# A change to a kernel

A Trainium2 kernel in raw Bass. Each change is traced through the code before it is run; then its result is given, and at the end why.

## The inputs

The reference program's inputs, by name, type and shape:

~~~text
L0_attn_x: float32 [4, 1024, 128]
L0_attn_w_q: float32 [128, 128]
L0_attn_w_k: float32 [128, 32]
L0_attn_w_v: float32 [128, 32]
L0_attn_w_o: float32 [128, 128]
L0_ffn_W_r: float32 [128, 128]
L0_ffn_W_k: float32 [128, 128]
L0_ffn_W_v: float32 [128, 128]
L0_ffn_mu_r: float32 [128]
L0_ffn_mu_k: float32 [128]
L1_attn_W_in: float32 [128, 128]
L1_attn_b_in: float32 [128]
L1_attn_log_A: float32 [128]
L1_attn_B_vec: float32 [128]
L1_attn_C: float32 [128, 128]
L1_attn_D: float32 [128]
L1_ffn_gate_w: float32 [8, 128]
L1_ffn_expert_gate: float32 [8, 352, 128]
L1_ffn_expert_up: float32 [8, 352, 128]
L1_ffn_expert_down: float32 [8, 128, 352]
L1_ffn_shared_gate: float32 [352, 128]
L1_ffn_shared_up: float32 [352, 128]
L1_ffn_shared_down: float32 [128, 352]
~~~

## The kernel

This version passes the check below. Parts that the changes do not touch are left out, as marked.

~~~python
from contextlib import ExitStack
import numpy as np
import concourse.bass as bass
# ... lines 4 to 9 stand in the diff
ds = bass.ds
P = 128
D = 128
B, T = 4, 1024
NT = B * T // P
TB = T // P
CH = 512
TC = CH // P
EPS = 1e-5
# ... lines 19 to 31 stand in the diff
    return n + 1
def start(sp, sems):
    for sem in sems:
        sp.sem_inc(sem, 1)
class Link:
    def __init__(self, eng, sem, base=0):
        self.eng, self.sem, self.base, self.n = eng, sem, base, 0
    def __call__(self, ins):
        ins.then_inc(self.sem, 1)
        self.n += 1
        self.eng.wait_ge(self.sem, self.base + self.n)
def sum_up(k, dve, written, count, passed, first, n):
    dve.wait_ge(written, count)
    dve.sem_inc(passed, 1)
    for j in range(n):
        last = dve.bn_stats(k.stats[:, ds(first + j, 1), :].rearrange("p a s -> p (a s)"),
                            k.x[:, ds(first + j, 1), :].rearrange("p a d -> p (a d)"))
    return last
def rstd_stage(k):
    nc = k.nc
    var_ready, root_ready, dve_link = k.sem("var_ready"), k.sem("root_ready"), k.sem("dve_link")
    mean_even, squares_even, mean_odd, squares_odd = (k.stats[:, :, j] for j in (1, 2, 4, 5))
    with nc.Block() as block:
        @block.scalar
        def _(act):
            act.wait_ge(var_ready, 1)
            act.activation(k.root[:, :], k.var[:, :], ACT.Sqrt, bias=k.eps[:, 0:1]).then_inc(root_ready, 1)
        @block.vector
        def _(dve):
            link = Link(dve, dve_link)
            dve.tensor_tensor(k.mean[:, :], mean_even, mean_odd, ALU.add)
            dve.tensor_tensor(k.var[:, :], squares_even, squares_odd, ALU.add)
            link(dve.tensor_tensor(k.root[:, :], mean_even, mean_odd, ALU.subtract))
            dve.tensor_scalar(k.mean[:, :], k.mean[:, :], 0.5, None, ALU.mult)
            link(dve.scalar_tensor_tensor(k.rstd[:, :], k.root[:, :], 0.25, k.root[:, :], ALU.mult, ALU.mult))
            dve.scalar_tensor_tensor(k.var[:, :], k.var[:, :], 1.0 / D, k.rstd[:, :], ALU.mult, ALU.add)\
# ... lines 68 to 73 stand in the diff
    x_in = [k.sem(f"x_in{b}") for b in range(B)]
    weights_in, consts, passed, summed = (k.sem(n) for n in ("weights_in", "consts", "passed", "summed"))
    with nc.Block() as block:
        @block.sync
        def _(sp):
            for b in range(B):
                sp.dma_start(k.x[:, b * TB:(b + 1) * TB, :], x_tiles[:, b * TB:(b + 1) * TB, :]).then_inc(x_in[b], 16)
            for dst, src in weights:
                sp.dma_start(dst, src).then_inc(weights_in, 16)
            sp.wait_ge(weights_in, 16 * len(weights))
        @block.gpsimd
        def _(pool):
            pool.memset(k.ident[:, :], 0.0).then_inc(consts, 1)
            pool.wait_ge(consts, 1)
# ... lines 88 to 96 stand in the diff
                last = sum_up(k, dve, x_in[b], 16, passed, b * TB, TB)
            last.then_inc(summed, 1)
            dve.wait_ge(summed, 1)
def normalise(k, dve, out, tile, n):
    for j in range(n):
        last = dve.tensor_scalar(out[:, j, :], k.x[:, ds(tile + j, 1), :].rearrange("p a d -> p (a d)"),
                                 k.mean[:, ds(tile + j, 1)],
                                 k.rstd[:, ds(tile + j, 1)], ALU.subtract, ALU.mult)
    return last
def turn(k, pe, out, tiles, n):
    for j in range(n):
        last = pe.transpose(out[:, j * P:(j + 1) * P], tiles[:, j, :], k.ident[:, :])
    return last
def token_mix_stage(k, w):
    nc = k.nc
    s = k.sems("xn_ready turned xt_ready mixed key_ready gate_ready value_ready relu_done squared tanh_done "
               "product_done added zeroed")
    (xn_ready, turned, xt_ready, mixed, key_ready, gate_ready, value_ready, relu_done, squared, tanh_done,
     product_done, added, zeroed) = s.values()
    dve_link, passed = k.sem("dve_link"), k.sem("passed")
    with ExitStack() as ctx:
        xn = [k.sb(f"xn{c}", [P, TC, D], ctx=ctx) for c in range(2)]
        xt = k.sb("xt", [P, 1 + T], ctx=ctx)
# ... lines 120 to 126 left out
        turn_ps = [k.ps(f"turn{c}", [P, CH], ctx) for c in range(2)]
        key_ps = [k.ps(f"key{c}", [P, CH], ctx) for c in range(2)]
        gate_ps = [k.ps(f"gate{c}", [P, TC, D], ctx) for c in range(2)]
        value_ps = [k.ps(f"value{c}", [P, TC, D], ctx) for c in range(2)]
        block = ctx.enter_context(nc.Block())
        @block.sync
        def _(sp):
            start(sp, s.values())
        @block.vector
        def _(dve):
# ... lines 137 to 203 left out
H, HKV, HD = 16, 4, 8
G = H // HKV
# ... lines 206 to 214 left out
    inv = (np.float32(1.0) / np.float32(10000.0) ** (np.arange(half, dtype=np.float32) * np.float32(2.0) / np.float32(HD)))
# ... lines 216 to 218 left out
def after(eng, sem, n):
    if not isinstance(n, int) or n > 0:
        eng.wait_ge(sem, nth(n))
# ... lines 222 to 225 left out
    s, dve_link = k.sems(names), k.sem("dve_link")
# ... lines 227 to 230 left out
        xn = [k.sb(f"xn{c}", [P, TC, D], ctx=ctx) for c in range(2)]
        xt = [k.sb(f"xt{c}", [P, CH], ctx=ctx) for c in range(2)]
# ... lines 233 to 238 left out
        turn_ps = k.ps("turn", [P, CH], ctx)
# ... lines 240 to 243 left out
        block = ctx.enter_context(nc.Block())
# ... lines 245 to 267 left out
        def _(pool):
            pool.memset(k.values[:, :, :, :], 0.0).then_inc(s["v_filled"], 1)
            pool.wait_ge(s["v_filled"], nth(1))
            pool.memset(k.values[:, :, :, HD:HD + 1], 1.0).then_inc(s["v_filled"], 1)
            pool.wait_ge(s["v_filled"], nth(2))
# ... lines 273 to 363 left out
        weights = [k.sb(f"weights{j}", [P, G, CH], ctx=ctx) for j in range(2)]
# ... lines 365 to 371 left out
        block = ctx.enter_context(nc.Block())
# ... lines 373 to 469 left out
            def values(i, n, half, kt):
                u = unit(i, n)
                pe.wait_ge(s["exp_done"], nth(u * 64 + half * 32 + kt * 4 + 4))
                if kt == 0:
                    after(pe, s["o_copied"], u * 2 + half)
                for r in range(G):
                    last = pe.matmul(pv_ps[r * 32:(r + 1) * 32, :], v2[n % 2][:, kt, :], weights[kt % 2][:, r, :],
                                     start=(kt == 0), stop=(kt == KT - 1))
                last.then_inc(s["pv_done"], 1)
# ... lines 479 to 577 left out
        def _(act):
            def half_unit(i, n, half, before):
                u = unit(i, n)
                for kt in range(KT):
                    m = half * 8 + kt
                    after(act, s["pv_done"], u * 16 + m - 1)
                    for r in range(G):
                        act.wait_ge(s["st_full"], nth(u * 64 + m * 4 + r + 1))
                        act.activation(weights[kt % 2][:, r, :], st_ps[r % 2][:, :], ACT.Exp, scale=SCALE)\
                           .then_inc(s["exp_done"], 1)
            run(act, half_unit)
def attention_out_stage(k, w):
    nc = k.nc
    s, passed = k.sems("gathered turned at_ready out_ready added"), k.sem("passed")
    with ExitStack() as ctx:
        at_rows = [k.sb(f"rows{c}", [P, TC, D], ctx=ctx) for c in range(2)]
        at_cols = [k.sb(f"cols{c}", [P, CH], ctx=ctx) for c in range(2)]
        turn_ps = [k.ps(f"turn{c}", [P, CH], ctx) for c in range(2)]
        out_ps = [k.ps(f"out{c}", [P, TC, D], ctx) for c in range(2)]
        block = ctx.enter_context(nc.Block())
        @block.sync
        def _(sp):
            start(sp, s.values())
        @block.scalar
        def _(act):
            with act.Fori(0, B) as i:
                for c in range(2):
                    act.wait_ge(s["turned"], nth(i * 2 + c))
                    for g in range(HKV):
                        last = act.activation(at_rows[c][:, :, g * 32:(g + 1) * 32],
                                              k.attended[:, ds(i * HKV + g, 1), c * TC:(c + 1) * TC, :]
                                              .rearrange("p a t v -> p (a t) v"), ACT.Copy)
                    last.then_inc(s["gathered"], 1)
                for c in range(2):
                    act.wait_ge(s["turned"], nth(i * 2 + c + 1))
                    act.wait_ge(s["out_ready"], nth(i * 2 + c))
                    act.activation(at_cols[c][:, :], turn_ps[c][:, :], ACT.Copy).then_inc(s["at_ready"], 1)
        @block.tensor
        def _(pe):
            with pe.Fori(0, B) as i:
                for c in range(2):
                    pe.wait_ge(s["gathered"], nth(i * 2 + c + 1))
                    pe.wait_ge(s["at_ready"], nth(i * 2 + c))
                    turn(k, pe, turn_ps[c], at_rows[c], TC).then_inc(s["turned"], 1)
                for c in range(2):
                    pe.wait_ge(s["at_ready"], nth(i * 2 + c + 1))
                    pe.wait_ge(s["added"], nth(i * 2 + c))
                    for j in range(TC):
                        last = pe.matmul(out_ps[c][:, j, :], at_cols[c][:, j * P:(j + 1) * P], w["o"][:, :],
                                         start=True, stop=True)
                    last.then_inc(s["out_ready"], 1)
        @block.vector
        def _(dve):
            with dve.Fori(0, B) as i:
                for c in range(2):
                    chunk = k.x[:, ds(i * TB + c * TC, TC), :]
                    dve.wait_ge(s["out_ready"], nth(i * 2 + c + 1))
                    dve.tensor_tensor(chunk, out_ps[c][:, :, :], chunk, ALU.add).then_inc(s["added"], 1)
                    sum_up(k, dve, s["added"], nth(i * 2 + c + 1), passed, i * TB + c * TC, TC)
# ... lines 637 to 758 stand in the diff
                    if n:
                        down(n - 1)
                    up(n, 1)
                    up(n, 2)
                down(NS - 1)
# ... lines 764 to 780 stand in the diff
    passed = k.sem("passed")
    with ExitStack() as ctx:
        xn = [k.sb(f"xn{c}", [P, TC, D], ctx=ctx) for c in range(2)]
        xt = [k.sb(f"xt{c}", [P, CH], ctx=ctx) for c in range(2)]
        drive = [k.sb(f"drive{c}", [P, CH], ctx=ctx) for c in range(2)]
        state = [k.sb(f"state{c}", [P, CH], ctx=ctx) for c in range(2)]
        decay, one_decay = k.sb("decay", [P, CH], ctx=ctx), k.sb("one_decay", [P, 1], ctx=ctx)
        skip, bias = k.sb("skip", [P, D], ctx=ctx), k.sb("bias", [P, 1], ctx=ctx)
        turn_ps = [k.ps(f"turn{c}", [P, CH], ctx) for c in range(2)]
        in_ps = [k.ps(f"in{c}", [P, CH], ctx) for c in range(2)]
        out_ps = [k.ps(f"out{c}", [P, TC, D], ctx) for c in range(2)]
        block = ctx.enter_context(nc.Block())
        @block.sync
        def _(sp):
            start(sp, s.values())
        @block.vector
        def _(dve):
            dve.tensor_scalar(skip[:, :], k.ident[:, :], w["skip"][:, 0:1], None, ALU.mult)
            dve.tensor_tensor(bias[:, :], w["b_in"][:, :], w["b_vec"][:, :], ALU.mult)
            dve.memset(decay[:, :], -1.0).then_inc(s["consts"], 1)
            dve.wait_ge(s["consts"], nth(1))
            dve.wait_ge(s["exp_ready"], nth(1))
            dve.tensor_scalar(decay[:, :], decay[:, :], one_decay[:, 0:1], None, ALU.mult).then_inc(s["consts"], 1)
            dve.wait_ge(s["consts"], nth(2))
            with dve.Fori(0, B) as i:
                for c in range(2):
                    dve.wait_ge(s["turned"], nth(i * 2 + c))
                    normalise(k, dve, xn[c], i * TB + c * TC, TC).then_inc(s["xn_ready"], 1)
# ... lines 809 to 815 left out
                for c in range(2):
                    chunk = k.x[:, ds(i * TB + c * TC, TC), :]
                    dve.wait_ge(s["out_ready"], nth(i * 2 + c + 1))
                    dve.tensor_tensor(chunk, out_ps[c][:, :, :], chunk, ALU.add).then_inc(s["added"], 1)
                    sum_up(k, dve, s["added"], nth(i * 2 + c + 1), passed, i * TB + c * TC, TC)
        @block.tensor
        def _(pe):
            pe.wait_ge(s["consts"], nth(2))
            with pe.Fori(0, B) as i:
# ... lines 825 to 828 left out
                for c in range(2):
                    pe.wait_ge(s["xt_ready"], nth(i * 2 + c + 1))
                    pe.wait_ge(s["driven"], nth(i * 2 + c))
                    pe.matmul(in_ps[c][:, :], w["in"][:, :], xt[c][:, :], start=True, stop=True).then_inc(s["input_ready"], 1)
                for c in range(2):
                    pe.wait_ge(s["scanned"], nth(i * 2 + c + 1))
                    pe.wait_ge(s["added"], nth(i * 2 + c))
                    for j in range(TC):
                        pe.matmul(out_ps[c][:, j, :], state[c][:, j * P:(j + 1) * P], w["out"][:, :], start=True, stop=False)
                        last = pe.matmul(out_ps[c][:, j, :], xt[c][:, j * P:(j + 1) * P], skip[:, :], start=False, stop=True)
                    last.then_inc(s["out_ready"], 1)
        @block.scalar
        def _(act):
            act.activation(one_decay[:, :], w["log_a"][:, :], ACT.Exp).then_inc(s["exp_ready"], 1)
            act.wait_ge(s["consts"], nth(2))
            with act.Fori(0, B) as i:
                for c in range(2):
                    act.wait_ge(s["turned"], nth(i * 2 + c + 1))
                    act.wait_ge(s["out_ready"], nth(i * 2))
                    act.activation(xt[c][:, :], turn_ps[c][:, :], ACT.Copy).then_inc(s["xt_ready"], 1)
# ... lines 849 to 853 left out
def store_stage(k, out):
    nc = k.nc
    stored = k.sem("stored")
    out_tiles = out.rearrange("b (t p) d -> p (b t) d", p=P)
    with nc.Block() as block:
        @block.sync
        def _(sp):
            for b in range(B):
                sp.dma_start(out_tiles[:, b * TB:(b + 1) * TB, :], k.x[:, b * TB:(b + 1) * TB, :]).then_inc(stored, 16)
            sp.wait_ge(stored, 16 * B)
WEIGHTS = {
    "mix_r": [P, D], "mix_k": [P, D], "mix_v": [P, D], "mu_r": [P, 1], "mu_k": [P, 1],
# ... lines 866 to 871 stand in the diff
        k = Core(nc, ctx)
# ... lines 873 to 886 stand in the diff
        with ExitStack() as attention:
            k.values, k.attended = (k.sb(n, [P, U, KT, VW], ctx=attention) for n in ("values", "attended"))
# ... lines 889 to 902 stand in the diff
        return v.reshape(D, 1)
    def swap(m, heads):
        return m.reshape(D, heads, 2, HD // 2)[:, :, ::-1].reshape(D, heads * HD)
    def by_feature(experts, shared):
        return np.concatenate([experts, shared[None]]).transpose(2, 0, 1)
    down = np.zeros((E + 1, 3 * P, D), np.float32)
    down[:, :F] = np.concatenate([a["L1_ffn_expert_down"], a["L1_ffn_shared_down"][None]]).transpose(0, 2, 1)
    return {
        "mix_r": a["L0_ffn_W_r"].T, "mix_k": a["L0_ffn_W_k"].T, "mix_v": a["L0_ffn_W_v"].T,
        "mu_r": column(a["L0_ffn_mu_r"]), "mu_k": column(a["L0_ffn_mu_k"]),
        "q": a["L0_attn_w_q"], "q_swap": swap(a["L0_attn_w_q"], H),
        "k": a["L0_attn_w_k"], "k_swap": swap(a["L0_attn_w_k"], HKV),
        "v": a["L0_attn_w_v"], "o": a["L0_attn_w_o"],
        "in": a["L1_attn_W_in"], "out": a["L1_attn_C"],
        "log_a": column(a["L1_attn_log_A"]), "b_in": column(a["L1_attn_b_in"]), "b_vec": column(a["L1_attn_B_vec"]),
        "skip": column(a["L1_attn_D"]), "router": a["L1_ffn_gate_w"].T,
# ... lines 919 to 924 stand in the diff
    from concourse.bass_utils import run_bass_kernel_spmd
    inputs = {n: np.asarray(v) for n, v in inputs.items()}
    nc = bacc.Bacc("TRN2", target_bir_lowering=False, num_devices=1)
    arrays = {"in_x": np.ascontiguousarray(inputs["L0_attn_x"])}
    arrays.update({"in_" + n: np.ascontiguousarray(v) for n, v in lay_out(inputs).items()})
    aps = {n: nc.dram_tensor(n, v.shape, F32, kind="ExternalInput").ap() for n, v in arrays.items()}
# ... lines 931 to 933 left out
~~~

## The check

Each version is built for the chip and then run in the instruction-level simulator with its race detector on. The run must end, and the outputs must be finite and agree with the reference within bounds. A version can fail by a data race, a semaphore race, a deadlock, NaN or inf, wrong values, a read of memory that it has not written, or a refusal by the build. The simulator fills memory that was never written with NaN and refuses most reads of bytes that still belong to an earlier tile.

## Change 1, to the kernel above

~~~diff
--- before.py
+++ after.py
@@ -4,6 +4,7 @@
 from concourse import mybir
 F32 = mybir.dt.float32
 BF16 = mybir.dt.bfloat16
+U32 = mybir.dt.uint32
 ALU = mybir.AluOpType
 ACT = mybir.ActivationFunctionType
 AX = mybir.AxisListType
@@ -19,13 +20,15 @@
 class Core:
     def __init__(self, nc, ctx):
         self.nc, self.ctx = nc, ctx
-        self.stage = ""
+        self.stage, self.used = "", []
     def sb(self, name, shape, dt=F32, ctx=None):
         return (ctx or self.ctx).enter_context(self.nc.sbuf_tensor(self.stage + name, shape, dt))
     def ps(self, name, shape, ctx, dt=F32):
         return ctx.enter_context(self.nc.psum_tensor(self.stage + name, shape, dt))
     def sem(self, name):
-        return self.ctx.enter_context(self.nc.semaphore(self.stage + name))
+        sem = self.nc.alloc_semaphore(name=self.stage + name)
+        self.used.append(sem)
+        return sem
     def sems(self, names):
         return {n: self.sem(n) for n in names.split()}
 def nth(n):
@@ -68,6 +71,17 @@
                .then_inc(var_ready, 1)
             dve.wait_ge(root_ready, 1)
             link(dve.reciprocal(k.rstd[:, :], k.root[:, :]))
+def recycle_stage(k):
+    nc = k.nc
+    numbers = sorted(sem.num for sem in k.used)
+    with nc.Block() as block:
+        @block.sync
+        def _(sp):
+            sp.sem_clear(range(numbers[0], numbers[-1] + 1))
+    assert numbers == list(range(numbers[0], numbers[-1] + 1)), numbers
+    for sem in k.used:
+        nc.release_semaphore(sem)
+    k.used.clear()
 def load_stage(k, x, weights):
     nc = k.nc
     x_tiles = x.rearrange("b (t p) d -> p (b t) d", p=P)
@@ -88,9 +102,7 @@
             pool.affine_select(out=k.ident[:, :], in_=k.ident[:, :], compare_op=ALU.not_equal, fill=1.0,
                                base=0, pattern=[[-1, P]], channel_multiplier=1).then_inc(consts, 1)
             pool.memset(k.eps[:, :], EPS).then_inc(consts, 1)
-            for e in range(E):
-                pool.memset(k.rank[:, :, e:e + 1], float(E - e)).then_inc(consts, 1)
-            pool.wait_ge(consts, 3 + E)
+            pool.wait_ge(consts, 3)
         @block.vector
         def _(dve):
             for b in range(B):
@@ -637,122 +649,208 @@
 E = 8
 F = 352
 HID = [(0, 128), (128, 128), (256, 96)]
-def route(k, dve, link, t, logits, shifted_ready, exp_ready, count):
-    n = logits.shape[1]
-    def wide(ap):
-        return ap.to_broadcast([P, n, E])
-    rank = k.rank[:, 0:n, :]
-    link(dve.reduce_max(t["one"][:, :, :], logits, AX.X))
-    dve.tensor_tensor(t["shifted"][:, :, :], logits, wide(t["one"][:, :, :]), ALU.subtract).then_inc(shifted_ready, 1)
-    dve.wait_ge(exp_ready, nth(count))
-    link(dve.reduce_sum(t["one"][:, :, :], t["prob"][:, :, :], AX.X))
-    link(dve.reciprocal(t["two"][:, :, :], t["one"][:, :, :]))
-    link(dve.tensor_tensor(t["prob"][:, :, :], t["prob"][:, :, :], wide(t["two"][:, :, :]), ALU.mult))
-    def pick(values, top, hot):
-        link(dve.reduce_max(top, values, AX.X))
-        link(dve.tensor_tensor(hot, values, wide(top), ALU.is_equal))
-        link(dve.tensor_tensor(t["shifted"][:, :, :], hot, rank, ALU.mult))
-        link(dve.reduce_max(t["place"][:, :, :], t["shifted"][:, :, :], AX.X))
-        link(dve.tensor_tensor(hot, rank, wide(t["place"][:, :, :]), ALU.is_equal))
-    pick(t["prob"][:, :, :], t["one"][:, :, :], t["hot1"][:, :, :])
-    link(dve.scalar_tensor_tensor(t["rest"][:, :, :], t["hot1"][:, :, :], -2.0, t["prob"][:, :, :], ALU.mult, ALU.add))
-    pick(t["rest"][:, :, :], t["two"][:, :, :], t["hot2"][:, :, :])
-    link(dve.tensor_tensor(t["hot1"][:, :, :], t["hot1"][:, :, :], t["hot2"][:, :, :], ALU.add))
-    link(dve.scalar_tensor_tensor(t["one"][:, :, :], t["one"][:, :, :], 1e-20, t["two"][:, :, :], ALU.add, ALU.add))
-    link(dve.reciprocal(t["two"][:, :, :], t["one"][:, :, :]))
-    link(dve.scalar_tensor_tensor(t["hot1"][:, :, :], t["hot1"][:, :, :], 0.5, t["prob"][:, :, :], ALU.mult, ALU.mult))
-    link(dve.tensor_tensor(t["comb"][:, :, :], t["hot1"][:, :, :], wide(t["two"][:, :, :]), ALU.mult))
-ROUTE_LINKS = 20
-def moe_stage(k, w):
-    nc = k.nc
-    s = k.sems("xn_ready turned xt_ready logits_ready shifted_ready exp_ready gate_ready silu_done hidden_done "
-               "down_done added")
-    passed, dve_link = k.sem("passed"), k.sem("dve_link")
-    EXPERTS = E + 1
+CHOICES = 2
+SLOT_TILES = CHOICES * NT + E
+SLOTS = SLOT_TILES * P
+ROW = D + 2
+NOWHERE = 2 * B * T * CHOICES
+FILL = 9
+def moe_constants():
+    def wide(v):
+        return np.broadcast_to(np.asarray(v, np.float32), (P, *np.shape(v)))
+    token = np.arange(NT)[None, :] * P + np.arange(P)[:, None]
+    return {
+        "rank": wide(np.broadcast_to(E - np.arange(E), (NT, E))),
+        "before": np.triu(np.ones((P, P), np.float32), 1),
+        "ones": np.ones((P, P), np.float32),
+        "runs": wide(np.broadcast_to(np.arange(NT) > 0, (E, NT))),
+        "tile_starts": wide(np.broadcast_to(P * np.arange(NT), (E, NT))),
+        "slot_tile": wide(np.broadcast_to(np.arange(SLOT_TILES)[:, None], (SLOT_TILES, E))),
+        "target": np.stack([token * CHOICES + c for c in range(CHOICES)], 1).astype(np.float32),
+    }
+CONSTANTS = {"rank": [P, NT, E], "before": [P, P], "ones": [P, P], "runs": [P, E, NT], "tile_starts": [P, E, NT],
+             "slot_tile": [P, SLOT_TILES, E], "target": [P, CHOICES, NT]}
+def fill_stage(k, buffers):
+    nc = k.nc
+    filler = k.sb("filler", [P, FILL, ROW])
+    made = k.sem("made")
+    with nc.Block() as block:
+        @block.gpsimd
+        def _(pool):
+            pool.memset(filler[:, :, :], 0.0).then_inc(made, 1)
+            pool.wait_ge(made, 1)
+            pool.memset(filler[:, :, D:D + 1], float(NOWHERE)).then_inc(made, 1)
+        @block.sync
+        def _(sp):
+            sp.wait_ge(made, 2)
+            for buffer in buffers:
+                parts = buffer.rearrange("(p m r) f -> p m (r f)", p=P, r=FILL)
+                for m in range(SLOT_TILES // FILL):
+                    sp.dma_start(parts[:, m, :], filler[:, :, :].rearrange("p r f -> p (r f)")).then_inc(k.filled, 16)
+FILLED = 16 * SLOT_TILES // FILL
+def route_stage(k, w, m):
+    nc = k.nc
+    s = {n: k.sem(n) for n in ("xn_ready turned xt_ready logits_ready copied shifted_ready exp_ready chosen counted "
+                               "dve_link rows_ready").split()}
+    CHUNKS = NT // TC
     with ExitStack() as ctx:
-        xn = [k.sb(f"xn{c}", [P, TC, D], ctx=ctx) for c in range(2)]
-        xt = [k.sb(f"xt{c}", [P, CH], ctx=ctx) for c in range(2)]
+        t = {n: k.sb(n, [P, NT, E], ctx=ctx) for n in "shifted prob rest hot hot1 hot2 place_in".split()}
+        t.update({n: k.sb(n, [P, NT, 1], ctx=ctx) for n in "one two place inv slot1 slot2".split()})
+        totals, up_to, offset, over = (k.sb(n, [P, E, NT], ctx=ctx) for n in ("totals", "up_to", "offset", "over"))
+        tiles, tiles_to, base = (k.sb(n, [P, E, 1], ctx=ctx) for n in ("tiles", "tiles_to", "base"))
+        passed_by, expert = k.sb("passed_by", [P, SLOT_TILES, E], ctx=ctx), k.sb("expert", [P, SLOT_TILES, 1], ctx=ctx)
+        turn_ps = [k.ps(f"turn{c}", [P, CH], ctx) for c in range(2)]
+        logits_ps = k.ps("logits", [P, NT, E], ctx)
+        before_ps, totals_ps = (k.ps(n, [P, NT, E], ctx) for n in ("before_ps", "totals_ps"))
+        block = ctx.enter_context(nc.Block())
+        @block.vector
+        def _(dve):
+            link = Link(dve, s["dve_link"])
+            def wide(ap):
+                return ap.to_broadcast([P, NT, E])
+            for c in range(CHUNKS):
+                for j in range(c * TC, (c + 1) * TC):
+                    last = dve.tensor_scalar(m["rows"][0][:, j, 0:D], k.x[:, j, :], k.mean[:, j:j + 1], k.rstd[:, j:j + 1],
+                                             ALU.subtract, ALU.mult)
+                last.then_inc(s["xn_ready"], 1)
+            dve.wait_ge(s["logits_ready"], 1)
+            link(dve.reduce_max(t["one"][:, :, :], logits_ps[:, :, :], AX.X))
+            dve.tensor_tensor(t["shifted"][:, :, :], logits_ps[:, :, :], wide(t["one"][:, :, :]), ALU.subtract)\
+               .then_inc(s["shifted_ready"], 1)
+            for c in range(CHOICES):
+                dve.tensor_copy(m["rows"][c][:, :, D:D + 1], w["target"][:, c, :].rearrange("p (n a) -> p n a", a=1))
+            dve.wait_ge(s["exp_ready"], 1)
+            link(dve.reduce_sum(t["one"][:, :, :], t["prob"][:, :, :], AX.X))
+            link(dve.reciprocal(t["two"][:, :, :], t["one"][:, :, :]))
+            link(dve.tensor_tensor(t["prob"][:, :, :], t["prob"][:, :, :], wide(t["two"][:, :, :]), ALU.mult))
+            def pick(values, top, hot):
+                link(dve.reduce_max(top, values, AX.X))
+                link(dve.tensor_tensor(hot, values, wide(top), ALU.is_equal))
+                link(dve.tensor_tensor(t["shifted"][:, :, :], hot, w["rank"][:, :, :], ALU.mult))
+                link(dve.reduce_max(t["place"][:, :, :], t["shifted"][:, :, :], AX.X))
+                return dve.tensor_tensor(hot, w["rank"][:, :, :], wide(t["place"][:, :, :]), ALU.is_equal)
+            link(pick(t["prob"][:, :, :], t["one"][:, :, :], t["hot1"][:, :, :]))
+            link(dve.scalar_tensor_tensor(t["rest"][:, :, :], t["hot1"][:, :, :], -2.0, t["prob"][:, :, :], ALU.mult, ALU.add))
+            link(pick(t["rest"][:, :, :], t["two"][:, :, :], t["hot2"][:, :, :]))
+            dve.tensor_tensor(t["hot"][:, :, :], t["hot1"][:, :, :], t["hot2"][:, :, :], ALU.add).then_inc(s["chosen"], 1)
+            link(dve.scalar_tensor_tensor(t["place"][:, :, :], t["one"][:, :, :], 1e-20, t["two"][:, :, :], ALU.add, ALU.add))
+            link(dve.reciprocal(t["inv"][:, :, :], t["place"][:, :, :]))
+            for c, top in enumerate(("one", "two")):
+                dve.scalar_tensor_tensor(m["rows"][c][:, :, D + 1:D + 2], t[top][:, :, :], 0.5, t["inv"][:, :, :],
+                                         ALU.mult, ALU.mult)
+            dve.wait_ge(s["counted"], 1)
+            link(dve.tensor_copy(totals[:, :, :], totals_ps[:, :, :].rearrange("p n e -> p e n")))
+            flat = [a[:, :, :].rearrange("p e n -> p (e n)") for a in (up_to, w["runs"], totals)]
+            link(dve.tensor_tensor_scan(flat[0], flat[1], flat[2], 0.0, ALU.mult, ALU.add))
+            dve.tensor_tensor(offset[:, :, :], up_to[:, :, :], totals[:, :, :], ALU.subtract)
+            link(dve.tensor_tensor(over[:, :, :], up_to[:, :, NT - 1:NT].to_broadcast([P, E, NT]), w["tile_starts"][:, :, :],
+                                   ALU.is_gt))
+            link(dve.reduce_sum(tiles[:, :, :], over[:, :, :], AX.X))
+            link(dve.tensor_tensor_scan(tiles_to[:, :, 0], w["ones"][:, 0:E], tiles[:, :, 0], 0.0, ALU.mult, ALU.add))
+            link(dve.tensor_tensor(base[:, :, :], tiles_to[:, :, :], tiles[:, :, :], ALU.subtract))
+            link(dve.scalar_tensor_tensor(offset[:, :, :], base[:, :, :].to_broadcast([P, E, NT]), float(P), offset[:, :, :],
+                                          ALU.mult, ALU.add))
+            link(dve.tensor_tensor(t["place_in"][:, :, :], before_ps[:, :, :], offset[:, :, :].rearrange("p e n -> p n e"),
+                                   ALU.add))
+            for c, (hot, slot) in enumerate((("hot1", "slot1"), ("hot2", "slot2"))):
+                link(dve.tensor_tensor(t[hot][:, :, :], t[hot][:, :, :], t["place_in"][:, :, :], ALU.mult))
+                link(dve.reduce_sum(t[slot][:, :, :], t[hot][:, :, :], AX.X))
+                dve.tensor_copy(m["slot"][c][:, :], t[slot][:, :, 0]).then_inc(s["rows_ready"], 1)
+            link(dve.tensor_tensor(passed_by[:, :, :], w["slot_tile"][:, :, :],
+                                   tiles_to[:, :, :].rearrange("p e a -> p a e").to_broadcast([P, SLOT_TILES, E]), ALU.is_ge))
+            link(dve.reduce_sum(expert[:, :, :], passed_by[:, :, :], AX.X))
+            dve.tensor_scalar(m["expert"][:, :], expert[:, :, 0], float(E - 1), None, ALU.min).then_inc(s["rows_ready"], 1)
+        @block.tensor
+        def _(pe):
+            def logits(c):
+                pe.wait_ge(s["xt_ready"], c + 1)
+                for j in range(c * TC, (c + 1) * TC):
+                    last = pe.matmul(logits_ps[:, j, :], m["xt"][:, j * P:(j + 1) * P], w["router"][:, :],
+                                     start=True, stop=True)
+                return last
+            for c in range(CHUNKS):
+                pe.wait_ge(s["xn_ready"], c + 1)
+                if c > 1:
+                    pe.wait_ge(s["xt_ready"], c - 1)
+                for j in range(TC):
+                    last = pe.transpose(turn_ps[c % 2][:, j * P:(j + 1) * P], m["rows"][0][:, c * TC + j, 0:D], k.ident[:, :])
+                last.then_inc(s["turned"], 1)
+                if c:
+                    logits(c - 1)
+            logits(CHUNKS - 1).then_inc(s["logits_ready"], 1)
+            pe.wait_ge(s["chosen"], 1)
+            pe.matmul(before_ps[:, :, :], w["before"][:, :], t["hot"][:, :, :], start=True, stop=True)
+            pe.matmul(totals_ps[:, :, :], w["ones"][:, :], t["hot"][:, :, :], start=True, stop=True)\
+              .then_inc(s["counted"], 1)
+        @block.scalar
+        def _(act):
+            for c in range(CHUNKS):
+                act.wait_ge(s["turned"], c + 1)
+                act.activation(m["xt"][:, c * CH:(c + 1) * CH], turn_ps[c % 2][:, :], ACT.Copy).then_inc(s["xt_ready"], 1)
+            act.wait_ge(s["shifted_ready"], 1)
+            act.activation(t["prob"][:, :, :], t["shifted"][:, :, :], ACT.Exp).then_inc(s["exp_ready"], 1)
+            for c in range(CHUNKS):
+                tiles_of = slice(c * TC, (c + 1) * TC)
+                act.activation(m["rows"][1][:, tiles_of, 0:D], m["rows"][0][:, tiles_of, 0:D], ACT.Copy)\
+                   .then_inc(s["copied"], 1)
+def shared_stage(k, w, m, slots, scattered):
+    nc = k.nc
+    s = k.sems("gate_ready silu_done hidden_done down_done added")
+    with ExitStack() as ctx:
         silu = [k.sb(f"silu{j}", [P, CH], ctx=ctx) for j in range(2)]
-        hidden = [[k.sb(f"hidden{j}{m}", [P, CH], ctx=ctx) for m in range(len(HID))] for j in range(2)]
-        t = {n: k.sb(n, [P, TB, E], ctx=ctx) for n in "shifted prob rest hot1 hot2 comb".split()}
-        t.update({n: k.sb(n, [P, TB, 1], ctx=ctx) for n in "one two place".split()})
-        turn_ps = k.ps("turn", [P, CH], ctx)
-        logits_ps = k.ps("logits", [P, TB, E], ctx)
+        hidden = [[k.sb(f"hidden{j}{n}", [P, CH], ctx=ctx) for n in range(len(HID))] for j in range(2)]
         gate_ps = [k.ps(f"gate{j}", [P, CH], ctx) for j in range(2)]
         up_ps = [k.ps(f"up{j}", [P, CH], ctx) for j in range(2)]
         down_ps = [k.ps(f"down{j}", [P, TC, D], ctx) for j in range(2)]
         block = ctx.enter_context(nc.Block())
+        NS, NH = 2, 2 * len(HID)
         @block.sync
         def _(sp):
             start(sp, s.values())
-        STEPS = [(c, e) for c in range(2) for e in range(EXPERTS)]
-        NS, NH = len(STEPS), len(STEPS) * len(HID)
+        @block.gpsimd
+        def _(pool):
+            pool.wait_ge(k.filled, k.fills)
+            for n in range(NT):
+                for c in range(CHOICES):
+                    pool.indirect_dma_start(slots[:, :], bass.IndirectOffsetOnAxis(m["slot"][c][:, n:n + 1], 0),
+                                            m["rows"][c][:, n, :], None).then_inc(scattered, 16)
         @block.vector
         def _(dve):
-            links = ROUTE_LINKS
             with dve.Fori(0, B) as i:
-                link = Link(dve, dve_link, i * links)
-                for c in range(2):
-                    dve.wait_ge(s["turned"], nth(i * 2 + c))
-                    normalise(k, dve, xn[c], i * TB + c * TC, TC).then_inc(s["xn_ready"], 1)
-                dve.wait_ge(s["logits_ready"], nth(i + 1))
-                route(k, dve, link, t, logits_ps[:, :, :], s["shifted_ready"], s["exp_ready"], i + 1)
                 def add(n):
-                    c, e = STEPS[n]
                     dve.wait_ge(s["down_done"], nth(i * NS + n + 1))
-                    if n:
-                        dve.wait_ge(s["added"], nth(i * NS + n))
-                    if e == E:
-                        chunk = k.x[:, ds(i * TB + c * TC, TC), :]
-                        last = dve.scalar_tensor_tensor(chunk, down_ps[n % 2][:, :, :], 0.5, chunk, ALU.mult, ALU.add)
-                    else:
-                        for j in range(TC):
-                            tile = k.x[:, ds(i * TB + c * TC + j, 1), :].rearrange("p a d -> p (a d)")
-                            last = dve.scalar_tensor_tensor(tile, down_ps[n % 2][:, j, :], t["comb"][:, c * TC + j, e:e + 1],
-                                                            tile, ALU.mult, ALU.add)
-                    last.then_inc(s["added"], 1)
+                    chunk = k.x[:, ds(i * TB + n * TC, TC), :]
+                    dve.scalar_tensor_tensor(chunk, down_ps[n][:, :, :], 0.5, chunk, ALU.mult, ALU.add)\
+                       .then_inc(s["added"], 1)
                 for n in range(NS):
-                    for m, (_, width) in enumerate(HID):
-                        q = n * len(HID) + m
+                    for h, (_, width) in enumerate(HID):
+                        q = n * len(HID) + h
                         dve.wait_ge(s["silu_done"], nth(i * NH + q + 1))
-                        if m == 0:
-                            after(dve, s["down_done"], i * NS + n - 1 if n else i * NS)
-                        dve.tensor_tensor(hidden[n % 2][m][0:width, :], silu[q % 2][0:width, :], up_ps[q % 2][0:width, :],
+                        if h == 0:
+                            dve.wait_ge(s["down_done"], nth(i * NS + (n - 1 if n else 0)))
+                        dve.tensor_tensor(hidden[n][h][0:width, :], silu[q % 2][0:width, :], up_ps[q % 2][0:width, :],
                                           ALU.mult).then_inc(s["hidden_done"], 1)
-                        if m == 1 and n:
+                        if h == 1 and n:
                             add(n - 1)
                 add(NS - 1)
-                sum_up(k, dve, s["added"], nth(i * NS + NS), passed, i * TB, TB)
-                assert link.n == links, link.n
         @block.tensor
         def _(pe):
             with pe.Fori(0, B) as i:
-                for c in range(2):
-                    pe.wait_ge(s["xn_ready"], nth(i * 2 + c + 1))
-                    pe.wait_ge(s["xt_ready"], nth(i * 2 + c))
-                    turn(k, pe, turn_ps, xn[c], TC).then_inc(s["turned"], 1)
-                pe.wait_ge(s["xt_ready"], nth(i * 2 + 2))
-                for j in range(TB):
-                    last = pe.matmul(logits_ps[:, j, :], xt[j // TC][:, (j % TC) * P:(j % TC + 1) * P], w["router"][:, :],
-                                     start=True, stop=True)
-                last.then_inc(s["logits_ready"], 1)
-                def up(n, m):
-                    c, e = STEPS[n]
-                    first, width = HID[m]
-                    q = n * len(HID) + m
+                def up(n, h):
+                    first, width = HID[h]
+                    q = n * len(HID) + h
+                    tokens = m["xt"][:, ds((i * NS + n) * CH, CH)]
                     after(pe, s["hidden_done"], i * NH + (q - 1 if q > 1 else 0))
-                    pe.matmul(gate_ps[q % 2][0:width, :], w["gate"][:, e, first:first + width], xt[c][:, :],
-                              start=True, stop=True)
-                    pe.matmul(up_ps[q % 2][0:width, :], w["up"][:, e, first:first + width], xt[c][:, :],
-                              start=True, stop=True).then_inc(s["gate_ready"], 1)
+                    pe.matmul(gate_ps[q % 2][0:width, :], w["gate"][:, E, first:first + width], tokens, start=True, stop=True)
+                    pe.matmul(up_ps[q % 2][0:width, :], w["up"][:, E, first:first + width], tokens, start=True, stop=True)\
+                      .then_inc(s["gate_ready"], 1)
                 def down(n):
-                    e = STEPS[n][1]
                     pe.wait_ge(s["hidden_done"], nth(i * NH + (n + 1) * len(HID)))
-                    after(pe, s["added"], i * NS + (n - 1 if n > 1 else 0))
+                    pe.wait_ge(s["added"], nth(i * NS + (n - 1 if n else 0)))
                     for j in range(TC):
-                        for m, (_, width) in enumerate(HID):
-                            last = pe.matmul(down_ps[n % 2][:, j, :], hidden[n % 2][m][0:width, j * P:(j + 1) * P],
-                                             w["down"][0:width, e, m, :], start=(m == 0), stop=(m == len(HID) - 1))
+                        for h, (_, width) in enumerate(HID):
+                            last = pe.matmul(down_ps[n][:, j, :], hidden[n][h][0:width, j * P:(j + 1) * P],
+                                             w["down"][0:width, E, h, :], start=(h == 0), stop=(h == len(HID) - 1))
                     last.then_inc(s["down_done"], 1)
                 for n in range(NS):
                     up(n, 0)
@@ -764,17 +862,166 @@
         @block.scalar
         def _(act):
             with act.Fori(0, B) as i:
-                for c in range(2):
-                    act.wait_ge(s["turned"], nth(i * 2 + c + 1))
-                    act.wait_ge(s["gate_ready"], nth(i * NH))
-                    act.activation(xt[c][:, :], turn_ps[:, :], ACT.Copy).then_inc(s["xt_ready"], 1)
-                act.wait_ge(s["shifted_ready"], nth(i + 1))
-                act.activation(t["prob"][:, :, :], t["shifted"][:, :, :], ACT.Exp).then_inc(s["exp_ready"], 1)
                 for q in range(NH):
                     width = HID[q % len(HID)][1]
                     act.wait_ge(s["gate_ready"], nth(i * NH + q + 1))
                     after(act, s["hidden_done"], i * NH + (q - 1 if q > 1 else 0))
                     act.activation(silu[q % 2][0:width, :], gate_ps[q % 2][0:width, :], ACT.Silu).then_inc(s["silu_done"], 1)
+def expert_stage(k, w, m, slots, results, scattered):
+    nc = k.nc
+    DEPTH = 8
+    s = k.sems("turned xt_ready gate_ready silu_done hidden_done hidden_turned ht_ready down_done scaled")
+    loaded, stored = ([k.sem(f"{n}{j}") for j in range(DEPTH)] for n in ("loaded", "stored"))
+    pool_passed = k.sem("pool_passed")
+    with ExitStack() as ctx:
+        rows = [k.sb(f"rows{j}", [P, ROW], ctx=ctx) for j in range(DEPTH)]
+        xt = [k.sb(f"xt{j}", [P, P], ctx=ctx) for j in range(DEPTH)]
+        silu, hidden = ([k.sb(f"{n}{j}", [P, F], ctx=ctx) for j in range(2)] for n in ("silu", "hidden"))
+        ht = [k.sb(f"ht{j}", [P, len(HID), P], ctx=ctx) for j in range(2)]
+        index = [k.sb(f"index{j}", [P, 1], U32, ctx) for j in range(DEPTH)]
+        y = [k.sb(f"y{j}", [P, D], ctx=ctx) for j in range(DEPTH)]
+        gate_ps, up_ps = ([k.ps(f"{n}{j}", [P, F], ctx) for j in range(2)] for n in ("gate", "up"))
+        turn_ps, ht_ps = k.ps("turn", [P, P], ctx), k.ps("ht", [P, len(HID), P], ctx)
+        down_ps = [k.ps(f"down{j}", [P, D], ctx) for j in range(2)]
+        block = ctx.enter_context(nc.Block())
+        def within(n):
+            return not isinstance(n, int) or 0 <= n < SLOT_TILES
+        def steps(eng, step, ahead):
+            for n in range(-ahead, DEPTH + 2):
+                step(n, n % DEPTH)
+            with eng.Fori(1, SLOT_TILES // DEPTH - 1) as i:
+                for j in range(2, DEPTH + 2):
+                    step(i * DEPTH + j, j % DEPTH)
+            for n in range(SLOT_TILES - DEPTH + 2, SLOT_TILES + 2):
+                step(n, n % DEPTH)
+        def turn_of(n, j):
+            return n // DEPTH if isinstance(n, int) else (n - j) // DEPTH
+        @block.sync
+        def _(sp):
+            start(sp, [*s.values(), *loaded])
+            sp.wait_ge(scattered, 16 * CHOICES * NT)
+            def load(n, j):
+                if within(n):
+                    after(sp, s["scaled"], n - DEPTH + 1)
+                    sp.dma_start(rows[j][:, :], slots[ds(n * P, P), :]).then_inc(loaded[j], 16)
+            steps(sp, load, 0)
+        @block.tensor
+        def _(pe):
+            experts = m["expert"]
+            def step(n, j):
+                if within(n):
+                    e = pe.value_load(experts[0:1, ds(n, 1)], min_val=0, max_val=E - 1)
+                    pe.wait_ge(s["xt_ready"], nth(n + 1))
+                    after(pe, s["hidden_done"], n - 1)
+                    for out, weights in ((gate_ps, w["gate"]), (up_ps, w["up"])):
+                        last = pe.matmul(out[j % 2][:, :], xt[j][:, :], weights[:, ds(e, 1), :].rearrange("p a f -> p (a f)"),
+                                         start=True, stop=True)
+                    last.then_inc(s["gate_ready"], 1)
+                if within(n - 1):
+                    pe.wait_ge(s["hidden_done"], nth(n))
+                    after(pe, s["ht_ready"], n - 1)
+                    for h, (first, width) in enumerate(HID):
+                        last = pe.transpose(ht_ps[0:width, h, :], hidden[(j - 1) % 2][:, first:first + width], k.ident[:, :])
+                    last.then_inc(s["hidden_turned"], 1)
+                if within(n + 2):
+                    q = (j + 2) % DEPTH
+                    pe.wait_ge(loaded[q], 16 * (turn_of(n + 2, q) + 1) + 1)
+                    after(pe, s["xt_ready"], n + 2)
+                    pe.transpose(turn_ps[:, :], rows[q][:, 0:D], k.ident[:, :]).then_inc(s["turned"], 1)
+                if within(n - 2):
+                    e = pe.value_load(experts[0:1, ds(n - 2, 1)], min_val=0, max_val=E - 1)
+                    pe.wait_ge(s["ht_ready"], nth(n - 1))
+                    after(pe, s["scaled"], n - 3)
+                    for h, (_, width) in enumerate(HID):
+                        last = pe.matmul(down_ps[j % 2][:, :], ht[j % 2][0:width, h, :],
+                                         w["down"][0:width, ds(e, 1), h, :].rearrange("p a f -> p (a f)"),
+                                         start=(h == 0), stop=(h == len(HID) - 1))
+                    last.then_inc(s["down_done"], 1)
+            steps(pe, step, 2)
+        @block.scalar
+        def _(act):
+            def step(n, j):
+                if within(n):
+                    act.wait_ge(s["gate_ready"], nth(n + 1))
+                    after(act, s["hidden_done"], n - 1)
+                    act.activation(silu[j % 2][:, :], gate_ps[j % 2][:, :], ACT.Silu).then_inc(s["silu_done"], 1)
+                if within(n - 1):
+                    act.wait_ge(s["hidden_turned"], nth(n))
+                    after(act, s["down_done"], n - 2)
+                    q = (j - 1) % 2
+                    act.activation(ht[q][:, 0:2, :], ht_ps[:, 0:2, :], ACT.Copy)
+                    act.activation(ht[q][0:HID[2][1], 2, :], ht_ps[0:HID[2][1], 2, :], ACT.Copy).then_inc(s["ht_ready"], 1)
+            steps(act, step, 0)
+        @block.vector
+        def _(dve):
+            def step(n, j):
+                if within(n):
+                    dve.wait_ge(s["silu_done"], nth(n + 1))
+                    after(dve, s["hidden_turned"], n - 1)
+                    dve.tensor_tensor(hidden[j % 2][:, :], silu[j % 2][:, :], up_ps[j % 2][:, :], ALU.mult)\
+                       .then_inc(s["hidden_done"], 1)
+                if within(n + 2):
+                    q = (j + 2) % DEPTH
+                    dve.wait_ge(s["turned"], nth(n + 3))
+                    after(dve, s["gate_ready"], n - 1)
+                    dve.tensor_scalar(xt[q][:, :], turn_ps[:, :], 1.0, None, ALU.mult).then_inc(s["xt_ready"], 1)
+                if within(n - 2):
+                    q = (j - 2) % DEPTH
+                    if not isinstance(n, int) or n - 2 >= DEPTH:
+                        dve.wait_ge(stored[q], 16 * turn_of(n - 2, q))
+                    dve.wait_ge(loaded[q], 16 * (turn_of(n - 2, q) + 1) + 1)
+                    dve.tensor_scalar(index[q][:, :], rows[q][:, D:D + 1], 1.0, None, ALU.mult)
+                    dve.wait_ge(s["down_done"], nth(n - 1))
+                    dve.tensor_scalar(y[q][:, :], down_ps[j % 2][:, :], rows[q][:, D + 1:D + 2], None, ALU.mult)\
+                       .then_inc(s["scaled"], 1)
+            steps(dve, step, 2)
+        @block.gpsimd
+        def _(pool):
+            def store(n, j):
+                if within(n):
+                    pool.wait_ge(s["scaled"], nth(n + 1))
+                    pool.sem_inc(pool_passed, 1)
+                    pool.indirect_dma_start(results[:, :], bass.IndirectOffsetOnAxis(index[j][:, :], 0), y[j][:, :], None,
+                                            bounds_check=B * T * CHOICES - 1, oob_is_err=False).then_inc(stored[j], 16)
+            steps(pool, store, 0)
+            for q in range(DEPTH):
+                pool.wait_ge(stored[q], 16 * (SLOT_TILES // DEPTH))
+def combine_stage(k, results, sums):
+    nc = k.nc
+    fetched = [k.sem(f"fetched{b}") for b in range(B)]
+    added, passed = k.sem("added"), k.sem("passed")
+    pairs = results.rearrange("(n p c) d -> p n (c d)", p=P, c=CHOICES)
+    with ExitStack() as ctx:
+        both = k.sb("both", [P, NT, CHOICES * D], ctx=ctx)
+        with nc.Block() as block:
+            @block.sync
+            def _(sp):
+                for b in range(B):
+                    tiles = slice(b * TB, (b + 1) * TB)
+                    sp.dma_start(both[:, tiles, :], pairs[:, tiles, :]).then_inc(fetched[b], 16)
+            @block.vector
+            def _(dve):
+                for b in range(B):
+                    tiles = slice(b * TB, (b + 1) * TB)
+                    dve.wait_ge(fetched[b], 16)
+                    for c in range(CHOICES):
+                        dve.tensor_tensor(k.x[:, tiles, :], k.x[:, tiles, :], both[:, tiles, c * D:(c + 1) * D], ALU.add)\
+                           .then_inc(added, 1)
+                        dve.wait_ge(added, b * CHOICES + c + 1)
+                    if sums:
+                        sum_up(k, dve, added, (b + 1) * CHOICES, passed, b * TB, TB)
+def mixture(k, stage, name, w, slots, results, last):
+    scattered = k.sem(name + "_scattered")
+    k.fills += FILLED
+    with ExitStack() as ctx:
+        m = {"rows": [k.sb(f"{name}_rows{c}", [P, NT, ROW], ctx=ctx) for c in range(CHOICES)],
+             "xt": k.sb(name + "_xt", [P, B * T], ctx=ctx),
+             "slot": [k.sb(f"{name}_slot{c}", [P, NT], U32, ctx) for c in range(CHOICES)],
+             "expert": k.sb(name + "_expert", [P, SLOT_TILES], U32, ctx)}
+        stage(name + "_route", route_stage, w, m)
+        stage(name + "_shared", shared_stage, w, m, slots, scattered)
+        stage(name + "_experts", expert_stage, w, m, slots, results, scattered)
+    stage(name + "_combine", combine_stage, results, not last)
 def recurrence_stage(k, w):
     nc = k.nc
     s = k.sems("xn_ready turned xt_ready input_ready driven scanned out_ready added exp_ready consts")
@@ -866,6 +1113,7 @@
     "q": [P, D], "q_swap": [P, D], "k": [P, HKV * HD], "k_swap": [P, HKV * HD], "v": [P, HKV * HD], "o": [P, D],
     "in": [P, D], "out": [P, D], "log_a": [P, 1], "b_in": [P, 1], "b_vec": [P, 1], "skip": [P, 1],
     "router": [P, E], "gate": [P, E + 1, F], "up": [P, E + 1, F], "down": [P, E + 1, 3, D],
+    **CONSTANTS,
 }
 def macaron_kernel(nc, x, sources, out):
     with ExitStack() as ctx:
@@ -873,14 +1121,18 @@
         k.x = k.sb("x", [P, NT, D])
         k.mean, k.var, k.root, k.rstd = (k.sb(n, [P, NT]) for n in ("mean", "var", "root", "rstd"))
         k.stats = k.sb("stats", [P, NT, 6])
-        k.ident, k.eps, k.rank = k.sb("ident", [P, P]), k.sb("eps", [P, 1]), k.sb("rank", [P, TB, E])
+        k.ident, k.eps = k.sb("ident", [P, P]), k.sb("eps", [P, 1])
+        k.filled, k.fills = ctx.enter_context(nc.semaphore("filled")), 0
         w = {n: k.sb("w_" + n, shape) for n, shape in WEIGHTS.items()}
+        slots = [nc.dram_tensor(f"slots{j}", (SLOTS, ROW), F32).ap() for j in range(2)]
+        results = [nc.dram_tensor(f"results{j}", (B * T * CHOICES, D), F32).ap() for j in range(2)]
         qd = nc.dram_tensor("query_parts", (U, PARTS, G * HD, T), BF16).ap()
         kd = nc.dram_tensor("key_parts", (U, PARTS, HD, T), BF16).ap()
         def stage(name, build, *args):
             k.stage = name + "_"
             build(k, *args)
         stage("load", load_stage, x, [(w[n][:], sources[n]) for n in WEIGHTS])
+        stage("fill", fill_stage, slots)
         stage("norm1", rstd_stage)
         stage("mix1", token_mix_stage, w)
         stage("norm2", rstd_stage)
@@ -889,14 +1141,15 @@
             stage("project", project_stage, w, qd, kd)
             stage("attend", attention_stage, qd, kd)
             stage("attended", attention_out_stage, w)
+        stage("recycle", recycle_stage)
         stage("norm3", rstd_stage)
         stage("mix2", token_mix_stage, w)
         stage("norm4", rstd_stage)
-        stage("moe1", moe_stage, w)
+        mixture(k, stage, "moe1", w, slots[0], results[0], False)
         stage("norm5", rstd_stage)
         stage("recur", recurrence_stage, w)
         stage("norm6", rstd_stage)
-        stage("moe2", moe_stage, w)
+        mixture(k, stage, "moe2", w, slots[1], results[1], True)
         stage("store", store_stage, out)
 def lay_out(a):
     def column(v):
@@ -919,6 +1172,7 @@
         "gate": by_feature(a["L1_ffn_expert_gate"], a["L1_ffn_shared_gate"]),
         "up": by_feature(a["L1_ffn_expert_up"], a["L1_ffn_shared_up"]),
         "down": down.reshape(E + 1, 3, P, D).transpose(2, 0, 1, 3),
+        **moe_constants(),
     }
 def kernel(**inputs):
     import concourse.bacc as bacc
~~~

### Trace

1. Diff in order.
- `Core`: `U32`, `used`; `sem` now calls `alloc_semaphore` and records the semaphore.
- `recycle_stage`: `sem_clear` over a number range, then release.
- `load_stage`: rank memsets go, `consts` wait becomes 3.
- Routing: `route`/`moe_stage` replaced by `fill_stage`, `route_stage`, `shared_stage`, `expert_stage`, `combine_stage`, `mixture`; new DRAM `slots`, `results`; semaphores `filled`, `scattered`, `loaded`, `stored`.
- `WEIGHTS` gains `CONSTANTS`; `lay_out` gains `moe_constants()`; `macaron_kernel` calls the new stages.

2. Load. Increments on `consts`: ident memset, `affine_select`, eps memset, three in all, matching `pool.wait_ge(consts, 3)`. `w["rank"]` is written by the weight DMAs, and `sp.wait_ge(weights_in, 16 * len(weights))` waits for the full total. Closed.

3. Recycle. Could the clear hit a live count? `k.filled` comes from `ctx.enter_context(nc.semaphore("filled"))`, so it is not in `k.used` and keeps its count. The others belong to blocks already ended. Contiguity of the numbers is asserted; the allocator is not printed.
After it come about 70 semaphores through the first combine, then 17, then about 49: 136 in all.

4. Fill shapes. `SLOT_TILES = 2*32+8 = 72`, `SLOTS = 9216`; `(p m r)` with p=128, r=9 gives m=8, equal to `72 // 9`. Every row of a buffer is written. `sp.wait_ge(made, 2)` follows both memsets. `filler` is allocated in `k.ctx`, so it outlives the DMAs. Shapes close.

5. Fill counting. Each buffer issues 8 DMAs of +16, 128 per buffer, 256 in all, every one on `k.filled`. The sync block ends with no wait on `filled`. `FILLED = 16*72//9 = 128`; `mixture` does `k.fills += FILLED`, so moe1 waits `pool.wait_ge(k.filled, 128)` and moe2 waits 256.
Question: does 128 mean that buffer 0 is full? All 16 DMAs are in flight together. The Trainium skill's DMA page says that completion is not FIFO per issuing engine, and that with two DMAs sharing a semaphore the later one's early engine increments can fill the count. So 128 can be reached with increments from `slots[1]` while a DMA of `slots[0]` still lacks some. The printed lines show no other wait on `filled` before moe1. The later writes are scatters into `slots[0]`; a late fill would overwrite a routed row. Only moe2's 256 is the full total. This stands open as a wait that different increments can meet.

6. Route, vector side. `one` is rewritten by `reduce_sum` after `exp_ready`, which depends on `shifted_ready`. `pick` ends linked. `hot` is signalled by `chosen`, PE waits for it, and `counted` covers both matmuls. One PSUM input at most per vector instruction. `up_to` restarts per expert because `runs` is 0 at n=0; `over` counts ceil(total/128) tiles; `base` is exclusive; the largest slot is below 9216, since the sum of ceilings is at most 64+8. Values stay exact in fp32.

7. Route, PE and ACT. `turn_ps` c=2 waits `xt_ready` 1, c=7 waits 6: the same-parity predecessor is drained. The scalar copy reads columns 0:D while vector writes column D and D+1, which are disjoint bytes. Closed.

8. Shared stage, NS=2, NH=6. q=0 at i=0: guards reach the primed 1. q=2 waits `hidden_done` one hidden beyond the prime, releasing banks of q=0. At i=3, n=1, `down` waits `added` nth(6): both banks drained by the previous trip. PE `down(0)` needs three hiddens, which vector finishes before `add(0)`. No cycle.

9. Scatter. `m["slot"]`, `m["rows"]` were finished in the route block. 64 scatters of +16 on `scattered`, and sync waits `16*2*32 = 1024`, the full total, before any load. Closed for `scattered`.

10. Expert stage trips. `steps` runs n=-2..9, then 10..65, then 66..73. n=0: `xt_ready` nth(1) comes from vector step -2, whose `turned` comes from PE step -2. n=10: `load` waits `scaled` for tile 2, the last reader of `rows[2]`; `loaded[2]` is awaited at 33 for its second turn. Here one DMA per semaphore is in flight, unlike step 5. n=73: only tile 71's down work remains. `gate_ps` prior use n-2 is covered by `hidden_done` n-1, `ht_ps` by `ht_ready` n-1, `ht` by `down_done` n-2, `down_ps` by `scaled` n-3. Among PE, scalar and vector no wait needs a later step, and `load` of tile n+2 waits only for `scaled` of tile n-6.

11. Stores. `y[q]` and `index[q]` are rewritten only after `stored[q]` reaches 16 times the turn. Padding rows carry 16384, above the 8191 bound, with `oob_is_err=False`; gate column zero. Every token and choice has a slot, so `results` is wholly written. Pool ends by awaiting each `stored[q]` at 144.

12. Combine. `fetched[b]` is separate per batch, each awaited at 16; adds are linked through `added`. Closed. PSUM in the expert stage needs 8 tiles, each under 2 KiB, for 8 banks. Mixture SBUF is about 73 KB resident, 50 KB of mixture data and less than 35 KB of stage data, well below 208 KiB.

13. Forecast. Everything but step 5 closes. The partial wait at 128 out of 256 increments is likely to be reported when the pool reaches it in moe1, as a semaphore race. A pass remains possible if the detector treats one queue's DMAs as completing in order.

Verdict before the run: it fails with a semaphore race (chance of passing: 30 in 100).

### Result

The version passed the check.

## Why change 1 passed

A near version was refused by the build:

~~~text
ValueError: Tensor name 'moe1_route_totals' already used (TensorDebugInfo(tensor_name='moe1_route_totals', format='NHC', shape=VecI64([128, 8, 32])))
  line 1011, in mixture: stage(name + "_route", route_stage, w, m)
  line 1123, in stage: build(k, *args)
  line 691, in route_stage: before_ps, totals_ps = k.ps("before", [P, NT, E], ctx), k.ps("totals", [P, NT, E], ctx)
  line 27, in ps: return ctx.enter_context(self.nc.psum_tensor(self.stage + name, shape, dt))
~~~

From that version to this one (the hunks that bear on the fault; 11 others are left out):

~~~diff
--- before.py
+++ after.py
@@ -689,5 +702,5 @@
         turn_ps = [k.ps(f"turn{c}", [P, CH], ctx) for c in range(2)]
         logits_ps = k.ps("logits", [P, NT, E], ctx)
-        before_ps, totals_ps = k.ps("before", [P, NT, E], ctx), k.ps("totals", [P, NT, E], ctx)
+        before_ps, totals_ps = (k.ps(n, [P, NT, E], ctx) for n in ("before_ps", "totals_ps"))
         block = ctx.enter_context(nc.Block())
         @block.vector
~~~

The place most easily broken is naming. The builder refuses a second tensor with a name already in use, whichever memory it is for; this rule comes from the message, not from a skill page. `sb` and `ps` both form the name as `self.stage + name`. In `route_stage` the SBUF tensor "totals" is `[P, E, NT]`, so it becomes `moe1_route_totals`.

The near version called `k.ps("totals", [P, NT, E], ctx)` under the same prefix. The shape in its message, `[128, 8, 32]`, is the SBUF tensor's, since E = 8 and NT = 32. The traceback ends in `ps`, so the PSUM tensor was the second claimant. Here `(k.ps(n, [P, NT, E], ctx) for n in ("before_ps", "totals_ps"))` makes the two names differ.

Elsewhere the prefixes separate the names: `norm4_moe1_expert`, which `mixture` makes while `k.stage` is still that of norm4, from `moe1_route_expert`, and moe1 from moe2. That build stopped inside the moe1 route, so its message tests nothing that the build reaches after that, such as the expert stage.

The PSUM banks also fit: five tensors of at most one bank in route, and eight in the expert stage. The run passed.

The trace in hindsight. Step 5 carried the forecast. It read `pool.wait_ge(k.filled, k.fills)` as a wait for 128 while 256 increments can be pending, without looking at the sync DMAs issued after the fills and awaited before moe1. The passing version still has those lines, and the run reported nothing. By the page the partial count alone does not prove that `slots[0]` is full, and the simulator pass does not settle the chip. Likely the fills no longer count as pending at that wait: all 16 are issued on sync, and later sync DMAs on all 16 engines, the table loads of the project stage, were awaited in full before moe1; by the DMA page each engine's increment lands only after every earlier write from that engine.

No step compared tensor names. Step 6 followed the scan over the totals and covered both counting matmuls, without setting the SBUF name "totals" beside that of `totals_ps`; `sb` and `ps` share one prefix in the printed `Core`. The counts in steps 4, 9, 10 and 11 hold on recounting. Step 3's 136 leaves out `stored` of the store stage; with it the count is 137.

To carry over. When a change adds SBUF and PSUM tensors in one stage, write out each full prefixed name and check that none repeats across the two memories. A partial wait on a semaphore shared by several DMAs in flight is a risk by the DMA page; check first whether later DMAs of the same queue, on the same engines and awaited in full, show that they have landed.
